# A change to a kernel

A Trainium2 kernel in raw Bass. Each change is traced through the code before it is run; then its result is given, and at the end why.

## The inputs

From the reference program:

~~~python
kernel_name = 'mk_vit_tower_postln_d1_tok_img256_r4_55465c'
~~~

The reference program's inputs, by name, type and shape:

~~~text
x: float32 [4, 1, 1024, 64]
L0_tok_d_gamma_batched: float32 [1024, 1024]
L0_tok_Wq: float32 [64, 64]
L0_tok_bq: float32 [64]
L0_tok_Wk: float32 [64, 64]
L0_tok_bk: float32 [64]
L0_tok_Wv: float32 [64, 64]
L0_tok_bv: float32 [64]
L0_tok_Wo: float32 [64, 64]
L0_tok_bo: float32 [64]
L0_tok_prelu_a: float32 []
L0_attn_W_in: float32 [64, 256]
L0_attn_b_in: float32 [256]
L0_attn_W_conv: float32 [128, 128]
L0_attn_b_conv: float32 [128]
L0_attn_A_log: float32 [128, 16]
L0_attn_W_bc: float32 [128, 32]
L0_attn_b_bc: float32 [32]
L0_attn_W_dt: float32 [128, 128]
L0_attn_b_dt: float32 [128]
L0_attn_W_out: float32 [128, 64]
L0_attn_b_out: float32 [64]
L0_ffn_route_id: int32 [64]
L0_ffn_Wi: float32 [128, 64]
L0_ffn_bi: float32 [128]
L0_ffn_Wr: float32 [2, 16, 128, 128]
L0_ffn_br: float32 [2, 16, 128]
L0_ffn_Ws: float32 [2, 1, 128, 128]
L0_ffn_bs: float32 [2, 1, 128]
L0_ffn_Wo: float32 [64, 128]
L0_ffn_bo: float32 [64]
~~~

## The kernel

This version passes the check below. Parts that the changes do not touch are left out, as marked.

~~~python
from contextlib import ExitStack
import concourse.bass as bass
from concourse import mybir
F32 = mybir.dt.float32
BF16 = mybir.dt.bfloat16
I32 = mybir.dt.int32
ALU = mybir.AluOpType
ACT = mybir.ActivationFunctionType
AX = mybir.AxisListType
P = 128
IMAGES = 4
T = 1024
D = 64
INNER = 128
STATES = 16
HID = 128
EXPERTS = 16
LAYERS = 2
HALF = T // 2
TILES = T // P
GROUPS = 64
GROUPS_IMG = GROUPS // IMAGES
GROUP = T // GROUPS_IMG
STEPS = STATES
EPS = 1e-5
USE_Q, USE_S, USE_CONV, USE_GATE, USE_BC, USE_DT = 0, 2, 18, 20, 22, 24
WORK_USES = 26
SCORES = []
for _count in (0, 2, 2, 2, 2, 2, 2, 2, 2, 0, 0, 0, 0, 0, 0, 0):
    _first = sum(len(x) for x in SCORES)
    SCORES.append(range(_first, _first + _count))
USE_YT, USE_OUT1, USE_X1, USE_H1, USE_F0, USE_L1, USE_L2, USE_OUT2 = 0, 2, 3, 4, 5, 7, 9, 11
TAIL_USES = 12
TAIL_SETUP = 2
EARLY, LATE = 0, 1
TAIL_AT = {
    (2, LATE): USE_YT, (3, LATE): USE_YT + 1, (4, LATE): USE_OUT1, (5, LATE): USE_X1, (9, LATE): USE_H1,
    (10, LATE): USE_F0, (11, LATE): USE_F0 + 1, (13, LATE): USE_L1, (14, LATE): USE_L1 + 1,
    (15, LATE): USE_L2, (16, LATE): USE_L2 + 1, (17, LATE): USE_OUT2,
}
LN_AT = (6, 18)
LAST_STEPS = LN_AT[1] + 4
PACK = [
    ("wqb", P), ("wkb", P), ("wvb", P), ("wo_tok", D), ("w_main_t", 2 * D), ("w_conv", INNER), ("b_main", 1),
    ("b_conv", 1), ("bo_tok", 1), ("prelu_a", 1), ("a_log", STATES),
    ("ident", P), ("w_gate", 2 * INNER), ("b_gate", 1), ("w_bc", 4 * 2 * STATES), ("b_bc", 1),
    ("w_dt", INNER), ("b_dt", 1), ("w_out", D), ("b_out", 1), ("w_i", HID), ("b_i", 1),
    ("w_o", D), ("b_o", D), ("b_r", LAYERS * HID), ("b_s", LAYERS), ("w_s", LAYERS * HID), ("expert", 1),
]
PACK_AT = {}
PACK_COLS = 0
# ... lines 52 to 54 left out
PACK_FIRST = PACK_AT["ident"][0]
def vit_layer(nc, xT, gammaT, packed, routed_w, route, out):
    with ExitStack() as ctx:
        def sb(name, shape, dt=F32):
            return ctx.enter_context(nc.sbuf_tensor(name, shape, dt))
        def ps(name, shape):
            return ctx.enter_context(nc.psum_tensor(name, shape, F32))
        def sem(name):
            return ctx.enter_context(nc.semaphore(name))
# ... lines 64 to 70 left out
        w_mc = sb("w_mc", [P, 2, INNER])
# ... lines 72 to 79 left out
        ln_s = sb("ln_s", [P, 5, TILES])
        x_in = sb("x_in", [P, T])
        qT = sb("qT", [P, T])
        sp_pos = sb("sp_pos", [P, T])
# ... lines 84 to 86 left out
        hT = sb("hT", [P, 2, HALF])
        bc = mixed[:, 0, :]
        xc = mixed[:, 1, :]
        gate = sb("gate", [P, 2, T])
        bc3 = sb("bc3", [P, 2, T], BF16)
        delta = sb("delta", [P, 2, T])
# ... lines 93 to 100 left out
        ln_x = sb("ln_x", [P, HALF])
        ln_q = sb("ln_q", [P, HALF])
# ... lines 103 to 109 left out
        work = ps("work", [P, T])
        acc_r = ps("acc_r", [P, HALF])
        tail = ps("tail", [P, HALF])
        c_dram = nc.dram_tensor("c_dram", (IMAGES, STATES, T), F32, kind="Internal").ap()
        def const(name, rows=P, row0=0):
            at, cols = PACK_AT[name]
            return pack[row0:row0 + rows, at:at + cols]
# ... lines 117 to 119 left out
        s_pack2 = sem("constants_loaded")
# ... lines 121 to 136 left out
        work_full = sem("work_full")
        work_read = sem("work_read")
        tail_full = sem("tail_full")
        tail_read = sem("tail_read")
# ... lines 141 to 143 left out
        prelu_part = sem("prelu_parts")
        h_ready = sem("h_ready")
        bc_hi = sem("bc_high_ready")
        bc_rest = sem("bc_rest_ready")
        bc_mid = sem("bc_middle_ready")
        bc_rest2 = sem("bc_rest2_ready")
        bc_split = sem("bc_split_ready")
        c_stored = sem("c_stored")
        sp_step = sem("softplus_steps")
        delta_ready = sem("delta_ready")
        u_ready = sem("u_ready")
        b_ready = sem("b_row_ready")
        decay_ready = sem("decay_ready")
        ub_ready = sem("ub_ready")
        scan_done = sem("scan_done")
        c_loaded = [sem(f"c_row_loaded_{i}") for i in range(4)]
        hc_ready = sem("hc_ready")
        hc_used = sem("hc_used")
        y_read = sem("y_read")
        ln_sum = sem("ln_sum")
        ln_cent = sem("ln_centred")
        ln_sq = sem("ln_squared")
        ln_var = sem("ln_variance")
        ln_std = sem("ln_variance_eps")
        ln_log = sem("ln_log_steps")
        ln_pow = sem("ln_scale_ready")
        ln_out = sem("ln_out")
        h1b_ready = sem("h1_with_bias")
        stored = sem("out_stored")
        PHASES = range(-1, IMAGES + 2)
        def last_steps(p, n):
            return [(b, m) for b, m in ((p - 2, n + STEPS), (p - 1, n)) if 0 <= b < IMAGES and m < LAST_STEPS]
        def step_of(p, n):
            head = p + 1 if p + 1 < IMAGES else None
            scan = p if 0 <= p < IMAGES else None
            return head, scan, last_steps(p, n), STEPS * p + n
        def work_use(image, use):
            return WORK_USES * image + use
        def tail_use(image, use):
            return TAIL_SETUP + TAIL_USES * image + use
        def tail_to_read(n, half_step):
            return TAIL_AT.get((n, EARLY) if half_step == LATE else (n - 1, LATE))
        def bcast(ap, shape):
            return ap.unsqueeze(2).broadcast_to(shape)
# ... lines 188 to 195 left out
            def load_c(k):
                b, n = k // STEPS, k % STEPS
                if n == 0:
                    sp.wait_ge(c_stored, 16 * (b + 1))
                if k >= 4:
                    sp.wait_ge(hc_ready, k - 3)
                sp.dma_start(c_row[:, k % 4, :], c_dram[b, n, :].partition_broadcast(P)).then_inc(c_loaded[k % 4], 16)
            def load_group(b, g):
                if b >= 1:
                    sp.wait_ge(tail_full, tail_use(b - 1, USE_L2 + g // 8) + 1)
                e = sp.value_load(route_x[0:1, GROUPS_IMG * b + g:GROUPS_IMG * b + g + 1],
                                  min_val=0, max_val=EXPERTS)
                sp.dma_start(group_w[:, g, :, :].unsqueeze(2), expert_w[:, :, bass.ds(e, 1), :])\
                    .then_inc(s_gw[g // 8], 16)
# ... lines 210 to 236 left out
        def _(pe):
# ... lines 238 to 243 left out
            def begin_work(image, use):
                if work_use(image, use) >= 2:
                    pe.wait_ge(work_read, work_use(image, use) - 1)
            def begin_tail(image, use):
                pe.wait_ge(tail_read, tail_use(image, use))
            def project(image, use, weights, moving):
                for i in range(2):
                    begin_work(image, use + i)
                    nc.tensor.matmul(work[:, i * HALF:(i + 1) * HALF], weights, moving[:, i * HALF:(i + 1) * HALF],
                                     start=True, stop=True).then_inc(work_full, 1)
            def states_in(k):
                b, n = k // STEPS, k % STEPS
                if n == 0:
                    pe.wait_ge(bc_split, b + 1)
                    if b == 0:
                        pe.wait_ge(s_sel, 1)
                if k:
                    pe.wait_ge(ub_ready, k)
                for i in range(2):
                    mm = nc.tensor.matmul(b_row[:, i * HALF:(i + 1) * HALF], sel[:, n, :],
                                          bc3[:, b % 2, i * HALF:(i + 1) * HALF], start=True, stop=True)
                mm.then_inc(b_ready, 1)
            def states_out(k):
                b, n = k // STEPS, k % STEPS
                pe.wait_ge(hc_ready, k + 1)
                if n == 0 and b:
                    pe.wait_ge(y_read, b)
                for c in range(TILES):
                    mm = nc.tensor.matmul(acc_y[:, c * P:(c + 1) * P], hc[:, k % 2, c * P:(c + 1) * P], ident,
                                          start=(n == 0 and c % 4 == 0), stop=(n == STATES - 1), is_transpose=True,
                                          skip_group_check=True)
                mm.then_inc(hc_used, 1)
            def queries(b):
                pe.wait_ge(s_x, 16 * (b + 1))
                if b == 0:
                    pe.wait_ge(s_ones, 2)
                    pe.wait_ge(s_wvo, 5)
                project(b, USE_Q, wqk[:, :], x_in)
            def values(b):
                if b:
                    pe.wait_ge(prelu_part, 2 * b)
                for c in range(TILES):
                    mm = nc.tensor.matmul(acc_r[:, c * D:(c + 1) * D], x_in[:, c * P:(c + 1) * P],
                                          wvo[:, :], start=True, stop=True)
                mm.then_inc(v_full, 1)
            def head_part(b, n):
                for unit in SCORES[n - 1] if n else ():
                    j = unit // 2
                    if unit % 2 == 0:
                        continue
                    pe.wait_ge(work_read, work_use(b, USE_S + unit) + 1)
                    if j == 0:
                        pe.wait_ge(v_ready, b + 1)
                    for i in range(2):
                        mm = nc.tensor.matmul(acc_r[D * i:D * i + D, :], v_sb[:, j, :],
                                              mixed[:, j % 2, i * HALF:(i + 1) * HALF],
                                              start=(j == 0), stop=(j == TILES - 1), skip_group_check=True)
                    mm.then_inc(gv_done, 1)
            def scores(b, n):
                for unit in SCORES[n + 1] if n + 1 < STEPS else ():
                    j, i = unit // 2, unit % 2
                    begin_work(b, USE_S + unit)
                    if unit == 0:
                        pe.wait_ge(work_read, work_use(b, USE_S))
                    nc.tensor.matmul(work[:, i * HALF:(i + 1) * HALF], x_in[:, j * P:(j + 1) * P],
                                     qT[:, i * HALF:(i + 1) * HALF], start=True, stop=True).then_inc(work_full, 1)
                if n in (11, 12):
                    head_projections(b, n, LATE)
            def head_projections(b, n, half_step):
                if n == 11:
                    if half_step == EARLY:
                        pe.wait_ge(h_ready, b + 1)
                        if b == 0:
                            pe.wait_ge(s_pack2, 16)
                    use, weights = ((USE_CONV, w_mc[:, :, :].rearrange("p i c -> p (i c)")),
                                    (USE_GATE, const("w_gate")))[half_step]
                    for i in range(2):
                        begin_work(b, use + i)
                        nc.tensor.matmul(work[:, i * HALF:(i + 1) * HALF], weights[:, i * INNER:(i + 1) * INNER],
                                         hT[:, b % 2, :], start=True, stop=True).then_inc(work_full, 1)
                if n == 12:
                    if half_step == EARLY:
                        pe.wait_ge(work_read, work_use(b, USE_CONV) + 2)
                        project(b, USE_BC, const("w_bc"), xc)
                    else:
                        project(b, USE_DT, const("w_dt"), xc)
            def last_part(b, n, half_step):
                use = TAIL_AT.get((n, half_step))
                if use is None:
                    return
                begin_tail(b, use)
                if use in (USE_YT, USE_YT + 1):
                    i = use - USE_YT
                    pe.wait_ge(y_read, b + 1)
                    for c in range(4 * i, 4 * i + 4):
                        mm = nc.tensor.transpose(tail[:, (c % 4) * P:(c % 4 + 1) * P], y_t[:, c * P:(c + 1) * P], ident)
                elif use == USE_OUT1:
                    pe.wait_ge(tail_read, tail_use(b, USE_YT) + 2)
                    for i in range(2):
                        mm = nc.tensor.matmul(tail[D * i:D * i + D, :], const("w_out"), yg[:, i * HALF:(i + 1) * HALF],
                                              start=True, stop=True, skip_group_check=True)
                elif use == USE_X1:
                    pe.wait_ge(tail_read, tail_use(b, USE_OUT1) + 1)
                    for c in range(TILES // 2):
                        mm = nc.tensor.transpose(tail[:, c * P:(c + 1) * P], yg[:, c * P:(c + 1) * P], ident)
                elif use == USE_H1:
                    pe.wait_ge(ln_out, 2 * b + 1)
                    for c in range(TILES // 2):
                        mm = nc.tensor.transpose(tail[:, c * P:(c + 1) * P], h1[:, c * P:(c + 1) * P], ident)
                elif use in (USE_F0, USE_F0 + 1):
                    i = use - USE_F0
                    mm = nc.tensor.matmul(tail[:, :], const("w_i", D, D * i), h1T[D * i:D * i + D, :],
                                          start=True, stop=True)
                elif use in (USE_L1, USE_L1 + 1, USE_L2, USE_L2 + 1):
                    layer, i = (use - USE_L1) // 2, (use - USE_L1) % 2
                    if layer == 0:
                        pe.wait_ge(s_gw[i], 16 * 8 * (b + 1))
                    for g in range(8 * i, 8 * i + 8):
                        mm = nc.tensor.matmul(tail[:, (g % 8) * GROUP:(g % 8 + 1) * GROUP], group_w[:, g, layer, :],
                                              f[:, g * GROUP:(g + 1) * GROUP], start=True, stop=True)
                elif use == USE_OUT2:
                    for c in range(TILES):
                        at = (2 * (c % 4) + c // 4) * D
                        mm = nc.tensor.matmul(tail[:, at:at + D], f[:, c * P:(c + 1) * P], const("w_o"),
                                              start=True, stop=True)
                mm.then_inc(tail_full, 1)
            queries(0)
            values(0)
            for p in PHASES:
                for n in range(STEPS):
                    head, scan, last, k = step_of(p, n)
                    if 0 <= k + 1 < STEPS * IMAGES:
                        states_in(k + 1)
                    for b, m in last:
                        last_part(b, m, EARLY)
                    if head is not None:
                        head_projections(head, n, EARLY)
                    if 0 <= k - 2 < STEPS * IMAGES:
                        states_out(k - 2)
                    if head is not None:
                        head_part(head, n)
                    for b, m in last:
                        last_part(b, m, LATE)
                    if head is not None:
                        scores(head, n)
                    if n == STEPS - 2 and p + 2 < IMAGES:
# ... lines 390 to 392 left out
                    if p == -1 and n == 13:
                        pe.wait_ge(s_rt, 2)
                        pe.wait_ge(tail_read, 1)
                        for layer in range(LAYERS):
                            mm = nc.tensor.matmul(tail[:, layer * GROUPS:(layer + 1) * GROUPS],
# ... lines 398 to 401 left out
        def _(act):
            act.dma_start(pack[:, 0:PACK_FIRST], packed[:, 0:PACK_FIRST]).then_inc(s_pack, 16)
            act.dma_start(pack[:, PACK_FIRST:], packed[:, PACK_FIRST:]).then_inc(s_pack2, 16)
            act.preload_act_table_set("natural_log_exp_and_others")
            act.dma_start(route_i[:, :], route.partition_broadcast(EXPERTS)).then_inc(s_route, 16)
            act.wait_ge(s_pack, 16)
            nc.scalar.activation(neg_a[:, :], const("a_log"), ACT.Exp).then_inc(s_ea, 1)
            def decay_of(k):
                b, n = k // STEPS, k % STEPS
                if n == 0:
                    act.wait_ge(delta_ready, b + 1)
                    if b == 0:
                        act.wait_ge(s_na, 1)
                if k >= 2:
                    act.wait_ge(scan_done, k - 1)
                nc.scalar.activation(decay[:, k % 2, :], delta[:, b % 2, :], ACT.Exp, scale=neg_a[:, n:n + 1])\
                    .then_inc(decay_ready, 1)
            def halves(b, use, dst, func, **kw):
                for i in range(2):
                    act.wait_ge(work_full, work_use(b, use + i) + 1)
                    nc.scalar.activation(dst[:, i * HALF:(i + 1) * HALF], work[:, i * HALF:(i + 1) * HALF], func, **kw)\
                        .then_inc(work_read, 1)
            def gates(b):
                if b >= 2:
                    act.wait_ge(tail_read, tail_use(b - 2, USE_YT + 1) + 1)
                halves(b, USE_GATE, gate[:, b % 2, :], ACT.Silu, bias=const("b_gate"))
                act.preload_act_table_set("natural_log_exp_and_others")
            def queries(b):
                if b:
                    act.wait_ge(bc_split, b)
                halves(b, USE_Q, qT, ACT.Copy)
            def head_part(b, n):
                if n == 0:
                    act.wait_ge(v_full, b + 1)
                    nc.scalar.activation(v_sb[:, :, :], acc_r[:, :].rearrange("p (c d) -> p c d", d=D), ACT.Copy)\
                        .then_inc(v_ready, 1)
                if n == 11:
                    if b == 0:
                        act.wait_ge(s_wvo, 5)
                        act.wait_ge(s_pack2, 16)
                    halves(b, USE_CONV, xc, ACT.Silu, bias=b_mc[:, :])
                if n == 12:
                    halves(b, USE_BC, bc, ACT.Identity, bias=const("b_bc"))
                    act.wait_ge(work_read, work_use(b, USE_BC) + 2)
                    if b >= 2:
                        act.wait_ge(b_ready, STEPS * (b - 1))
                    nc.scalar.activation(bc3[:, b % 2, :], bc, ACT.Copy).then_inc(bc_hi, 1)
                if n == 13:
                    act.wait_ge(bc_rest, b + 1)
                    nc.scalar.activation(bc3[D:P, b % 2, :], qT[D:P, :], ACT.Copy).then_inc(bc_mid, 1)
                    if b >= 2:
                        act.wait_ge(decay_ready, STEPS * (b - 1))
                    if b:
                        act.wait_ge(delta_ready, b)
                    for i in range(2):
                        act.wait_ge(work_full, work_use(b, USE_DT + i) + 1)
                        at = slice(i * HALF, (i + 1) * HALF)
                        nc.scalar.activation(delta[:, b % 2, at], work[:, at], ACT.Abs, bias=const("b_dt"))\
                            .then_inc(sp_step, 1)
                        nc.scalar.activation(sp_pos[:, at], work[:, at], ACT.Relu, bias=const("b_dt"))\
                            .then_inc(work_read, 1)
                    act.wait_ge(sp_step, 4 * b + 2)
                    nc.scalar.activation(delta[:, b % 2, :], delta[:, b % 2, :], ACT.Exp, scale=-1.0).then_inc(sp_step, 1)
                    act.wait_ge(sp_step, 4 * b + 3)
                    nc.scalar.activation(delta[:, b % 2, :], delta[:, b % 2, :], ACT.Ln, bias=1.0).then_inc(sp_step, 1)
            def last_part(b, n, half_step):
                if (n, half_step) == (1, LATE):
                    act.wait_ge(hc_used, STEPS * (b + 1))
                    nc.scalar.activation(y_t[:, :], acc_y[:, :], ACT.Copy).then_inc(y_read, 1)
                if half_step == EARLY and n - 2 in LN_AT:
                    count = 2 * b + LN_AT.index(n - 2)
                    act.wait_ge(ln_std, count + 1)
                    nc.scalar.activation(ln_s[:, 3, :], ln_s[:, 2, :], ACT.Ln).then_inc(ln_log, 1)
                    act.wait_ge(ln_log, 2 * count + 1)
                    nc.scalar.activation(ln_s[:, 3, :], ln_s[:, 3, :], ACT.Exp, scale=-0.5).then_inc(ln_log, 1)
                use = tail_to_read(n, half_step)
                if use == USE_H1:
                    act.wait_ge(tail_full, tail_use(b, use) + 1)
                    nc.scalar.activation(h1T, tail[:, :], ACT.Copy).then_inc(tail_read, 1)
                if use in (USE_F0, USE_F0 + 1):
                    i = use - USE_F0
                    act.wait_ge(tail_full, tail_use(b, use) + 1)
                    nc.scalar.activation(f[:, i * HALF:(i + 1) * HALF], tail[:, :], ACT.Relu, bias=const("b_i"))\
                        .then_inc(tail_read, 1)
                if use in (USE_L1, USE_L1 + 1, USE_L2, USE_L2 + 1):
                    layer, i = (use - USE_L1) // 2, (use - USE_L1) % 2
                    act.wait_ge(tail_full, tail_use(b, use) + 1)
                    for g in range(8 * i, 8 * i + 8):
                        op = nc.scalar.activation(f[:, g * GROUP:(g + 1) * GROUP],
                                                  tail[:, (g % 8) * GROUP:(g % 8 + 1) * GROUP], ACT.Relu,
                                                  bias=group_b[:, layer, GROUPS_IMG * b + g:GROUPS_IMG * b + g + 1])
                    op.then_inc(tail_read, 1)
            queries(0)
            for p in PHASES:
                for n in range(STEPS):
                    head, scan, last, k = step_of(p, n)
                    if head is not None and n == 12:
                        gates(head)
                    if 0 <= k + 1 < STEPS * IMAGES:
                        decay_of(k + 1)
                    if head is not None and n == 14:
                        act.wait_ge(bc_rest2, head + 1)
                        nc.scalar.activation(bc3[96:P, head % 2, :], qT[96:P, :], ACT.Copy).then_inc(bc_split, 1)
                    for b, m in last:
                        last_part(b, m, EARLY)
                    if head is not None:
                        head_part(head, n)
                    for b, m in last:
                        last_part(b, m, LATE)
                    if n == STEPS - 1 and p + 2 < IMAGES:
                        queries(p + 2)
        @block.gpsimd
        def _(pool):
            nc.gpsimd.memset(sel[:, :, :], 0.0).then_inc(s_sel0, 1)
            for i, lo in enumerate((0, 64, 96)):
                pool.wait_ge(s_sel0, i + 1)
                nc.gpsimd.affine_select(out=sel[:, :, :], in_=sel[:, :, :], compare_op=ALU.not_equal, fill=1.0,
                                        base=-lo, pattern=[[-1, STATES], [0, P]], channel_multiplier=1)\
                    .then_inc(s_sel if lo == 96 else s_sel0, 1)
            def combine_weights():
                pool.wait_ge(s_pack2, 16)
                for layer in range(LAYERS):
                    at = PACK_AT["w_s"][0] + layer * HID
                    nc.gpsimd.tensor_tensor(expert_w[:, layer, EXPERTS, :], pack[:, at:at + HID], ident, ALU.add)\
                        .then_inc(s_ws, 1)
                pool.wait_ge(s_ws, 2)
                pool.wait_ge(s_rw, 16)
                for layer in range(LAYERS):
                    w = expert_w[:, layer, 0:EXPERTS, :]
                    nc.gpsimd.tensor_tensor(w, w, expert_w[:, layer, EXPERTS, :].unsqueeze(1)
                                            .broadcast_to([P, EXPERTS, HID]), ALU.add).then_inc(s_cw, 1)
                pool.wait_ge(s_cw, 2)
                pool.sem_inc(s_cw, 1)
            def weigh(k):
                pool.wait_ge(scan_done, k + 1)
                pool.wait_ge(c_loaded[k % 4], 16 * (k // 4 + 1))
                if k >= 2:
                    pool.wait_ge(hc_used, k - 1)
                nc.gpsimd.tensor_tensor(hc[:, k % 2, :], h[:, k % 3, :], c_row[:, k % 4, :], ALU.mult)\
                    .then_inc(hc_ready, 1)
            def head_part(b, n):
                if n == 12:
                    pool.wait_ge(bc_hi, b + 1)
                    nc.gpsimd.tensor_tensor(qT[:, :], bc, bc3[:, b % 2, :], ALU.subtract).then_inc(bc_rest, 1)
                if n == 14:
                    pool.wait_ge(sp_step, 4 * b + 4)
                    pool.wait_ge(work_read, work_use(b, USE_DT) + 2)
                    nc.gpsimd.tensor_tensor(delta[:, b % 2, :], delta[:, b % 2, :], sp_pos[:, :], ALU.add)\
                        .then_inc(delta_ready, 1)
            def last_part(b, n):
                if n == LN_AT[0]:
                    pool.wait_ge(tail_read, tail_use(b, USE_X1) + 1)
                    if b:
                        pool.wait_ge(stored, 32 * b)
                    nc.gpsimd.tensor_tensor(ln_q[:, :], ln_x[:, :], ln_x[:, :], ALU.mult).then_inc(ln_sq, 1)
                if n == 10:
                    pool.wait_ge(ln_out, 2 * b + 1)
                    if b:
                        pool.wait_ge(tail_read, tail_use(b - 1, USE_OUT2) + 1)
                    nc.gpsimd.tensor_tensor(h1b[:, :].rearrange("p (c d) -> p c d", d=D),
                                            h1[:, :].rearrange("p (c d) -> p c d", d=D),
                                            const("b_o").unsqueeze(1).broadcast_to([P, TILES, D]), ALU.add)\
                        .then_inc(h1b_ready, 1)
                if n == LN_AT[1]:
                    pool.wait_ge(ln_cent, b + 1)
                    if b:
                        pool.wait_ge(stored, 32 * b)
                    nc.gpsimd.tensor_tensor(ln_q[:, :], ln_x[:, :], ln_x[:, :], ALU.mult).then_inc(ln_sq, 1)
                if n - 2 in LN_AT:
                    count = 2 * b + LN_AT.index(n - 2)
                    v, r, t = ln_s[:, 2, :], ln_s[:, 3, :], ln_s[:, 4, :]
                    pool.wait_ge(ln_log, 2 * count + 2)
                    nc.gpsimd.tensor_tensor(t, r, r, ALU.mult).then_inc(ln_pow, 1)
                    pool.wait_ge(ln_pow, 4 * count + 1)
                    nc.gpsimd.tensor_tensor(t, t, v, ALU.mult).then_inc(ln_pow, 1)
                    pool.wait_ge(ln_pow, 4 * count + 2)
                    nc.gpsimd.tensor_scalar(t, t, -0.5, 1.5, ALU.mult, ALU.add).then_inc(ln_pow, 1)
                    pool.wait_ge(ln_pow, 4 * count + 3)
                    nc.gpsimd.tensor_tensor(r, r, t, ALU.mult).then_inc(ln_pow, 1)
            for p in PHASES:
                for n in range(STEPS):
                    head, scan, last, k = step_of(p, n)
                    if 0 <= k - 1 < STEPS * IMAGES:
                        weigh(k - 1)
                    if head is not None:
                        head_part(head, n)
                    for b, m in last:
                        last_part(b, m)
# ... lines 590 to 592 left out
        def _(dve):
            nc.vector.memset(x_in[D:P, :], 0.0).then_inc(s_ones, 1)
            nc.vector.memset(w_mc[:, :, :], 0.0).then_inc(s_mc0, 1)
            dve.wait_ge(s_ones, 1)
            nc.vector.memset(x_in[D:D + 1, :], 1.0).then_inc(s_ones, 1)
# ... lines 598 to 602 left out
            for i in range(2):
                nc.vector.tensor_copy(w_mc[D * i:D * i + D, i, :], tail[D * i:D * i + D, 192:192 + INNER])\
                    .then_inc(s_wvo, 1)
            nc.vector.tensor_tensor(b_mc[:, :], tail[:, 320:321], const("b_conv"), ALU.add).then_inc(s_wvo, 1)
            dve.wait_ge(s_wvo, 5)
            dve.sem_inc(tail_read, 1)
            dve.wait_ge(s_ea, 1)
            nc.vector.tensor_scalar(neg_a[:, :], neg_a[:, :], -1.0, None, ALU.mult).then_inc(s_na, 1)
            def routes():
                dve.wait_ge(s_route, 16)
                dve.wait_ge(s_pack2, 16)
                nc.vector.tensor_copy(route_f[:, :], route_i[:, :]).then_inc(s_rt, 1)
                dve.wait_ge(s_rt, 1)
# ... lines 616 to 619 left out
                nc.vector.scalar_tensor_tensor(out=route_ok[:, 1, :], in0=route_f[0:1, :], scalar=float(EXPERTS - 1),
                                               in1=route_ok[:, 0, :], op0=ALU.is_le, op1=ALU.mult).then_inc(s_rt, 1)
                dve.wait_ge(s_rt, 4)
                nc.vector.scalar_tensor_tensor(out=route_ok[:, 0, :], in0=route_f[0:1, :], scalar=float(EXPERTS),
# ... lines 624 to 628 left out
            def group_bias():
                dve.wait_ge(tail_full, 2)
                for layer in range(LAYERS):
                    at = PACK_AT["b_s"][0] + layer
                    op = nc.vector.tensor_scalar(group_b[:, layer, :], tail[:, layer * GROUPS:(layer + 1) * GROUPS],
                                                 pack[:, at:at + 1], None, ALU.add)
                op.then_inc(tail_read, 1)
            def drive(k):
                b, n = k // STEPS, k % STEPS
                if n == 0:
                    dve.wait_ge(u_ready, b + 1)
                dve.wait_ge(b_ready, k + 1)
                if k >= 2:
                    dve.wait_ge(scan_done, k - 1)
                nc.vector.tensor_tensor(ub[:, k % 2, :], u[:, b % 2, :], b_row[:, :], ALU.mult).then_inc(ub_ready, 1)
            def scan_step(k):
                dve.wait_ge(ub_ready, k + 1)
                dve.wait_ge(decay_ready, k + 1)
                if k >= 3:
                    dve.wait_ge(hc_ready, k - 2)
                nc.vector.tensor_tensor_scan(h[:, k % 3, :], decay[:, k % 2, :], ub[:, k % 2, :], 0.0,
                                             ALU.mult, ALU.add).then_inc(scan_done, 1)
            def head_part(b, n):
                for unit in SCORES[n]:
                    j, i = unit // 2, unit % 2
                    at = slice(i * HALF, (i + 1) * HALF)
                    if b == 0:
                        dve.wait_ge(s_gam[j], 16)
                    dve.wait_ge(work_full, work_use(b, USE_S + unit) + 1)
                    if b and unit == 0:
                        dve.wait_ge(bc_rest, b)
# ... lines 660 to 664 left out
                    nc.vector.tensor_tensor(mixed[:, j % 2, at], gam[:, j, at], work[:, at], ALU.mult)\
                        .then_inc(work_read, 1)
            def prelu(b):
                dve.wait_ge(gv_done, TILES * (b + 1))
                for i, op in enumerate((ALU.min, ALU.max)):
                    nc.vector.tensor_scalar(pre[:, i, :], acc_r[:, :], const("bo_tok"), 0.0, ALU.add, op)\
                        .then_inc(prelu_part, 1)
                dve.wait_ge(prelu_part, 2 * b + 2)
                if b >= 2:
                    dve.wait_ge(tail_read, tail_use(b - 2, USE_OUT1) + 1)
                nc.vector.scalar_tensor_tensor(out=hT[:, b % 2, :], in0=pre[:, 0, :], scalar=const("prelu_a"),
                                               in1=pre[:, 1, :], op0=ALU.mult, op1=ALU.add).then_inc(h_ready, 1)
            def rows(ap):
                return ap.rearrange("p (c d) -> p c d", d=D)
            def norm(count, part, dst, src=None):
                x3 = rows(ln_x[:, :])
                if part == 0:
                    nc.vector.tensor_reduce(ln_s[:, 0, :], src, AX.X, ALU.add).then_inc(ln_sum, 1)
                    dve.wait_ge(ln_sum, count + 1)
                    nc.vector.scalar_tensor_tensor(out=x3, in0=bcast(ln_s[:, 0, :], [P, TILES, D]), scalar=-1.0 / D,
                                                   in1=src, op0=ALU.mult, op1=ALU.add)\
                        .then_inc(tail_read if count % 2 == 0 else ln_cent, 1)
                if part == 1:
                    dve.wait_ge(ln_sq, count + 1)
                    nc.vector.tensor_reduce(ln_s[:, 1, :], rows(ln_q[:, :]), AX.X, ALU.add).then_inc(ln_var, 1)
                    dve.wait_ge(ln_var, count + 1)
                    nc.vector.tensor_scalar(ln_s[:, 2, :], ln_s[:, 1, :], 1.0 / D, EPS, ALU.mult, ALU.add)\
                        .then_inc(ln_std, 1)
                if part == 2:
                    dve.wait_ge(ln_pow, 4 * (count + 1))
                    nc.vector.tensor_tensor(dst, x3, bcast(ln_s[:, 3, :], [P, TILES, D]), ALU.mult).then_inc(ln_out, 1)
            def last_part(b, n, half_step):
                use = tail_to_read(n, half_step)
                if use in (USE_YT, USE_YT + 1):
                    at = slice((use - USE_YT) * HALF, (use - USE_YT + 1) * HALF)
                    dve.wait_ge(tail_full, tail_use(b, use) + 1)
                    dve.wait_ge(work_read, work_use(b, USE_GATE) + 2)
                    nc.vector.tensor_tensor(yg[:, at], gate[:, b % 2, at], tail[:, :], ALU.mult).then_inc(tail_read, 1)
                if use == USE_OUT1:
                    dve.wait_ge(tail_full, tail_use(b, use) + 1)
                    nc.vector.scalar_tensor_tensor(out=yg[:, 0:HALF], in0=tail[:, :], scalar=const("b_out"),
                                                   in1=hT[:, b % 2, :], op0=ALU.add, op1=ALU.add).then_inc(tail_read, 1)
                if use == USE_X1:
                    dve.wait_ge(tail_full, tail_use(b, use) + 1)
                    norm(2 * b, 0, None, rows(tail[:, :]))
                if use == USE_OUT2:
                    dve.wait_ge(tail_full, tail_use(b, use) + 1)
                    dve.wait_ge(h1b_ready, b + 1)
                    nc.vector.tensor_tensor(ln_x[:, :], tail[:, :], h1b[:, :], ALU.add).then_inc(tail_read, 1)
                    dve.wait_ge(tail_read, tail_use(b, use) + 1)
                    norm(2 * b + 1, 0, None, rows(ln_x[:, :]))
                if (n, half_step) == (LN_AT[0] + 1, LATE):
                    norm(2 * b, 1, None)
                if (n, half_step) == (LN_AT[0] + 3, EARLY):
                    if b:
                        dve.wait_ge(h1b_ready, b)
                    norm(2 * b, 2, rows(h1[:, :]))
                if (n, half_step) == (LN_AT[1] + 1, LATE):
                    norm(2 * b + 1, 1, None)
                if (n, half_step) == (LN_AT[1] + 3, EARLY):
                    norm(2 * b + 1, 2, rows(res[:, :]))
            for p in PHASES:
                for n in range(STEPS):
                    head, scan, last, k = step_of(p, n)
                    if scan is not None:
                        drive(k)
                    if head is not None and n == 10:
                        prelu(head)
                    for b, m in last:
                        last_part(b, m, EARLY)
                    if head is not None:
                        head_part(head, n)
                    if scan is not None:
                        scan_step(k)
                    for b, m in last:
                        last_part(b, m, LATE)
                    if head is not None and n == 13:
                        dve.wait_ge(bc_mid, head + 1)
                        nc.vector.tensor_tensor(qT[96:P, :], qT[96:P, :], bc3[96:P, head % 2, :], ALU.subtract)\
                            .then_inc(bc_rest2, 1)
                    if head is not None and n == 15:
                        dve.wait_ge(delta_ready, head + 1)
                        nc.vector.tensor_tensor(u[:, head % 2, :], delta[:, head % 2, :], xc, ALU.mult)\
                            .then_inc(u_ready, 1)
                    if p == -1 and n == 1:
                        routes()
                    if p == -1 and n == 13:
                        group_bias()
def kernel(**inputs):
# ... lines 754 to 761 left out
    def place(name, value, row0=0, col0=0):
        at = PACK_AT[name][0] + col0
        packed[row0:row0 + value.shape[0], at:at + value.shape[1]] = value
# ... lines 765 to 804 left out
    args = [nc.dram_tensor(name, v.shape, mybir.dt.from_np(v.dtype), kind="ExternalInput").ap()
            for name, v in arrays.items()]
    out = nc.dram_tensor("out", (IMAGES, T, D), F32, kind="ExternalOutput").ap()
# ... lines 808 to 811 left out
~~~

## The check

Each version is built for the chip and then run in the instruction-level simulator with its race detector on. The run must end, and the outputs must be finite and agree with the reference within bounds. A version can fail by a data race, a semaphore race, a deadlock, NaN or inf, wrong values, a read of memory that it has not written, or a refusal by the build. The simulator fills memory that was never written with NaN and refuses most reads of bytes that still belong to an earlier tile.

## Change 1, to the kernel above

~~~diff
--- before.py
+++ after.py
@@ -150,6 +150,7 @@
         bc_split = sem("bc_split_ready")
         c_stored = sem("c_stored")
         sp_step = sem("softplus_steps")
+        sp_pos_ready = sem("softplus_positive_ready")
         delta_ready = sem("delta_ready")
         u_ready = sem("u_ready")
         b_ready = sem("b_row_ready")
@@ -441,7 +442,6 @@
                         act.wait_ge(s_pack2, 16)
                     halves(b, USE_CONV, xc, ACT.Silu, bias=b_mc[:, :])
                 if n == 12:
-                    halves(b, USE_BC, bc, ACT.Identity, bias=const("b_bc"))
                     act.wait_ge(work_read, work_use(b, USE_BC) + 2)
                     if b >= 2:
                         act.wait_ge(b_ready, STEPS * (b - 1))
@@ -451,23 +451,27 @@
                     nc.scalar.activation(bc3[D:P, b % 2, :], qT[D:P, :], ACT.Copy).then_inc(bc_mid, 1)
                     if b >= 2:
                         act.wait_ge(decay_ready, STEPS * (b - 1))
-                    if b:
-                        act.wait_ge(delta_ready, b)
                     for i in range(2):
-                        act.wait_ge(work_full, work_use(b, USE_DT + i) + 1)
+                        act.wait_ge(sp_pos_ready, 2 * b + i + 1)
                         at = slice(i * HALF, (i + 1) * HALF)
                         nc.scalar.activation(delta[:, b % 2, at], work[:, at], ACT.Abs, bias=const("b_dt"))\
-                            .then_inc(sp_step, 1)
-                        nc.scalar.activation(sp_pos[:, at], work[:, at], ACT.Relu, bias=const("b_dt"))\
                             .then_inc(work_read, 1)
-                    act.wait_ge(sp_step, 4 * b + 2)
+                    act.wait_ge(work_read, work_use(b, USE_DT) + 2)
                     nc.scalar.activation(delta[:, b % 2, :], delta[:, b % 2, :], ACT.Exp, scale=-1.0).then_inc(sp_step, 1)
-                    act.wait_ge(sp_step, 4 * b + 3)
+                    act.wait_ge(sp_step, 2 * b + 1)
                     nc.scalar.activation(delta[:, b % 2, :], delta[:, b % 2, :], ACT.Ln, bias=1.0).then_inc(sp_step, 1)
             def last_part(b, n, half_step):
                 if (n, half_step) == (1, LATE):
                     act.wait_ge(hc_used, STEPS * (b + 1))
                     nc.scalar.activation(y_t[:, :], acc_y[:, :], ACT.Copy).then_inc(y_read, 1)
+                if half_step == LATE and n in LN_AT:
+                    if n == LN_AT[0]:
+                        act.wait_ge(tail_read, tail_use(b, USE_X1) + 1)
+                    else:
+                        act.wait_ge(ln_cent, b + 1)
+                    if b:
+                        act.wait_ge(stored, 32 * b)
+                    nc.scalar.activation(ln_q[:, :], ln_x[:, :], ACT.Square).then_inc(ln_sq, 1)
                 if half_step == EARLY and n - 2 in LN_AT:
                     count = 2 * b + LN_AT.index(n - 2)
                     act.wait_ge(ln_std, count + 1)
@@ -543,17 +547,15 @@
                 if n == 12:
                     pool.wait_ge(bc_hi, b + 1)
                     nc.gpsimd.tensor_tensor(qT[:, :], bc, bc3[:, b % 2, :], ALU.subtract).then_inc(bc_rest, 1)
+                if n == 13:
+                    pool.wait_ge(bc_mid, b + 1)
+                    nc.gpsimd.tensor_tensor(qT[:, :], qT[:, :], bc3[:, b % 2, :], ALU.subtract).then_inc(bc_rest2, 1)
                 if n == 14:
-                    pool.wait_ge(sp_step, 4 * b + 4)
-                    pool.wait_ge(work_read, work_use(b, USE_DT) + 2)
+                    pool.wait_ge(sp_step, 2 * b + 2)
+                    pool.wait_ge(sp_pos_ready, 2 * b + 2)
                     nc.gpsimd.tensor_tensor(delta[:, b % 2, :], delta[:, b % 2, :], sp_pos[:, :], ALU.add)\
                         .then_inc(delta_ready, 1)
             def last_part(b, n):
-                if n == LN_AT[0]:
-                    pool.wait_ge(tail_read, tail_use(b, USE_X1) + 1)
-                    if b:
-                        pool.wait_ge(stored, 32 * b)
-                    nc.gpsimd.tensor_tensor(ln_q[:, :], ln_x[:, :], ln_x[:, :], ALU.mult).then_inc(ln_sq, 1)
                 if n == 10:
                     pool.wait_ge(ln_out, 2 * b + 1)
                     if b:
@@ -562,22 +564,6 @@
                                             h1[:, :].rearrange("p (c d) -> p c d", d=D),
                                             const("b_o").unsqueeze(1).broadcast_to([P, TILES, D]), ALU.add)\
                         .then_inc(h1b_ready, 1)
-                if n == LN_AT[1]:
-                    pool.wait_ge(ln_cent, b + 1)
-                    if b:
-                        pool.wait_ge(stored, 32 * b)
-                    nc.gpsimd.tensor_tensor(ln_q[:, :], ln_x[:, :], ln_x[:, :], ALU.mult).then_inc(ln_sq, 1)
-                if n - 2 in LN_AT:
-                    count = 2 * b + LN_AT.index(n - 2)
-                    v, r, t = ln_s[:, 2, :], ln_s[:, 3, :], ln_s[:, 4, :]
-                    pool.wait_ge(ln_log, 2 * count + 2)
-                    nc.gpsimd.tensor_tensor(t, r, r, ALU.mult).then_inc(ln_pow, 1)
-                    pool.wait_ge(ln_pow, 4 * count + 1)
-                    nc.gpsimd.tensor_tensor(t, t, v, ALU.mult).then_inc(ln_pow, 1)
-                    pool.wait_ge(ln_pow, 4 * count + 2)
-                    nc.gpsimd.tensor_scalar(t, t, -0.5, 1.5, ALU.mult, ALU.add).then_inc(ln_pow, 1)
-                    pool.wait_ge(ln_pow, 4 * count + 3)
-                    nc.gpsimd.tensor_tensor(r, r, t, ALU.mult).then_inc(ln_pow, 1)
             for p in PHASES:
                 for n in range(STEPS):
                     head, scan, last, k = step_of(p, n)
@@ -674,6 +660,19 @@
                     dve.wait_ge(tail_read, tail_use(b - 2, USE_OUT1) + 1)
                 nc.vector.scalar_tensor_tensor(out=hT[:, b % 2, :], in0=pre[:, 0, :], scalar=const("prelu_a"),
                                                in1=pre[:, 1, :], op0=ALU.mult, op1=ALU.add).then_inc(h_ready, 1)
+            def states(b):
+                for i in range(2):
+                    dve.wait_ge(work_full, work_use(b, USE_BC + i) + 1)
+                    at = slice(i * HALF, (i + 1) * HALF)
+                    nc.vector.tensor_scalar(bc[:, at], work[:, at], const("b_bc"), None, ALU.add).then_inc(work_read, 1)
+            def step_sizes(b):
+                if b:
+                    dve.wait_ge(delta_ready, b)
+                for i in range(2):
+                    dve.wait_ge(work_full, work_use(b, USE_DT + i) + 1)
+                    at = slice(i * HALF, (i + 1) * HALF)
+                    nc.vector.tensor_scalar(sp_pos[:, at], work[:, at], const("b_dt"), 0.0, ALU.add, ALU.max)\
+                        .then_inc(sp_pos_ready, 1)
             def rows(ap):
                 return ap.rearrange("p (c d) -> p c d", d=D)
             def norm(count, part, dst, src=None):
@@ -691,7 +690,16 @@
                     nc.vector.tensor_scalar(ln_s[:, 2, :], ln_s[:, 1, :], 1.0 / D, EPS, ALU.mult, ALU.add)\
                         .then_inc(ln_std, 1)
                 if part == 2:
-                    dve.wait_ge(ln_pow, 4 * (count + 1))
+                    v, r, t = ln_s[:, 2, :], ln_s[:, 3, :], ln_s[:, 4, :]
+                    dve.wait_ge(ln_log, 2 * count + 2)
+                    nc.vector.tensor_tensor(t, r, r, ALU.mult).then_inc(ln_pow, 1)
+                    dve.wait_ge(ln_pow, 3 * count + 1)
+                    nc.vector.scalar_tensor_tensor(out=t, in0=t, scalar=-0.5, in1=v, op0=ALU.mult, op1=ALU.mult)\
+                        .then_inc(ln_pow, 1)
+                    dve.wait_ge(ln_pow, 3 * count + 2)
+                    nc.vector.scalar_tensor_tensor(out=r, in0=t, scalar=1.5, in1=r, op0=ALU.add, op1=ALU.mult)\
+                        .then_inc(ln_pow, 1)
+                    dve.wait_ge(ln_pow, 3 * count + 3)
                     nc.vector.tensor_tensor(dst, x3, bcast(ln_s[:, 3, :], [P, TILES, D]), ALU.mult).then_inc(ln_out, 1)
             def last_part(b, n, half_step):
                 use = tail_to_read(n, half_step)
@@ -730,6 +738,8 @@
                         drive(k)
                     if head is not None and n == 10:
                         prelu(head)
+                    if head is not None and n == 13:
+                        step_sizes(head)
                     for b, m in last:
                         last_part(b, m, EARLY)
                     if head is not None:
@@ -738,10 +748,8 @@
                         scan_step(k)
                     for b, m in last:
                         last_part(b, m, LATE)
-                    if head is not None and n == 13:
-                        dve.wait_ge(bc_mid, head + 1)
-                        nc.vector.tensor_tensor(qT[96:P, :], qT[96:P, :], bc3[96:P, head % 2, :], ALU.subtract)\
-                            .then_inc(bc_rest2, 1)
+                    if head is not None and n == 12:
+                        states(head)
                     if head is not None and n == 15:
                         dve.wait_ge(delta_ready, head + 1)
                         nc.vector.tensor_tensor(u[:, head % 2, :], delta[:, head % 2, :], xc, ALU.mult)\
~~~

### Trace

1. The hunks in order:
- A new semaphore `sp_pos_ready` is made.
- ACT step 12 loses `halves(b, USE_BC, bc, ...)`, and its `work_read` wait stays.
- ACT step 13 loses the Relu into `sp_pos` and the `delta_ready` wait. Abs now waits on `sp_pos_ready` and increments `work_read`. `sp_step` falls from 4 to 2 per image.
- ACT gains a Square of `ln_x` into `ln_q`, incrementing `ln_sq`.
- Pool gains a full-height subtract on `qT` at step 13 (`bc_rest2`); of its step 14 waits the one on `sp_step` is renumbered and the one on `work_read` becomes one on `sp_pos_ready`.
- Pool loses the two squares and the four-instruction `ln_pow` chain.
- DVE gains `states` (work banks into `bc`, `work_read`) and `step_sizes` (work banks into `sp_pos`, `sp_pos_ready`).
- `norm` part 2 takes a three-instruction `ln_pow` chain.
- DVE calls `step_sizes` early in step 13 and `states` at the end of step 12, and drops its own `bc_rest2` subtract.

2. `sp_pos_ready` counts for image b: `step_sizes` adds 2, ACT waits for `2 * b + i + 1`, and Pool for `2 * b + 2`. For b=0 these are 1, 2 and 2; for b=3 they are 7, 8 and 8. DVE alone increments it. The counts agree.

3. `sp_step`: Exp makes it 2b+1, Ln makes it 2b+2, and Pool waits for 2b+2. For b=3 that is 7, 8 and 8. ACT alone increments it.

4. Does moving the BC reader keep `work_read` meaningful? For image 0 the uses are CONV 18 and 19, GATE 20 and 21, BC 22 and 23, DT 24 and 25. PE guards each with `pe.wait_ge(work_read, work_use(image, use) - 1)`. Use u therefore needs u-1 increments, taken to mean that uses 0 to u-2 have been read. Even uses lie in columns 0 to 511 of `work` and odd uses in columns 512 to 1023, which are two banks.
- That meaning holds only if the increments arrive in use order.
- Before the change ACT read 18 through 25 in its own program order. Now GATE is read by ACT (`gates`) and BC by DVE (`states`).

5. By hand for image 0, phase -1. PE at step 11 late issues GATE0 (use 20) and GATE1 (use 21). At step 12 early it passes `work_use(b, USE_CONV) + 2` = 20. `begin_work` for BC0 then waits for `work_read` 21, meaning GATE0 has been read. GATE1's read need not be done. BC0 goes into bank 0 and `work_full` becomes 23.
- DVE in `states` waits only `dve.wait_ge(work_full, work_use(b, USE_BC + i) + 1)`, which is 23, then reads bank 0 and increments `work_read`.
- ACT waits for `work_full` 22, reads GATE1 from bank 1 and increments `work_read`.
- Nothing orders these two reads: DVE's chain goes back through BC0 to GATE0's read only.

6. What waits on the value they share? `begin_work` for BC1 (use 23) waits for `work_read` 22. Either ACT's GATE1 increment or DVE's BC0 increment can supply the 22nd. If DVE supplies it, PE writes BC1 into bank 1 while ACT still reads GATE1 there. The Trainium skill's page on the big picture says that the engines run in parallel and synchronize only through semaphores. The usual timing may let ACT finish first, but no wait makes it so.

7. Could an earlier wait close it? On DVE in phase -1 there is no scan and no last part, `SCORES[12]` is empty, and `prelu` at step 10 precedes GATE. On PE no wait for 22 by a separate route stands between GATE1 and BC1. ACT's `act.wait_ge(work_read, work_use(b, USE_BC) + 2)` comes after `gates` and holds ACT only. The question stays open, and it recurs for images 1 to 3.

8. How did the kernel handle its other change of reader? From Q (ACT) to scores (DVE), `if unit == 0: pe.wait_ge(work_read, work_use(b, USE_S))` makes both Q reads finish before unit 0 is written. From scores to CONV, `h_ready` stands behind `gv_done`, which stands behind all score reads. Both are closed; GATE to BC has no such line.

9. From BC to DT: DT0 waits for 23 and DT1 for 24. ACT has waited for 24 at step 12 before any Abs, so both BC reads precede ACT's DT increments. That handover is ordered.

10. The DT banks are read twice. DVE reads first, ACT's Abs follows on `sp_pos_ready`, and only Abs increments `work_read`, so PE cannot refill early. ACT's Abs on half 0 and DVE on half 1 use different banks. The write of `sp_pos` waits `delta_ready` b, which covers Pool's earlier read. Abs overwriting `delta` needs the older `u` read done: the new `sp_pos_ready` comes from a later DVE instruction behind DVE's `delta_ready` wait and older work in its FIFO, and b >= 2 keeps `decay_ready`.

11. Can the new order hang? ACT at step 12 has issued `gates` and `decay_of(k + 1)` before waiting for 24, so `scan_step(k)` on DVE has its decay and `states` is reached. Pool's step 12 needs `bc_hi`, which ACT gives after 24. Pool's step 13 needs `bc_mid`, and ACT's step 14 needs `bc_rest2`; each is supplied in turn. No cycle.

12. Pool's full `qT` subtract: rows 96 to 127 get the value used by ACT's step 14 copy. Rows 64 to 95 were already copied, as `bc_mid` orders, and rows 0 to 63 have no later reader before `queries` rewrites `qT` behind `bc_split`. Values hold.

13. Square: ACT waits for the X1 `tail_read` or for `ln_cent`, plus `stored`. DVE's part 1 waits `ln_sq` count+1 in the next step, after ACT's late part. `ln_pow` is 3 per count: waits 1, 2 and 3 for count 0, 22, 23 and 24 for count 7. The algebra r·(1.5 − 0.5·r²·v) is unchanged. The operands are legal, with one PSUM tensor input at most in each new DVE instruction.

14. Weighing: steps 5 to 7 leave one fault, `work_read` incremented by ACT (GATE1) and DVE (BC0) without order while PE waits for 22. Its first form is a wait that different increments can meet; the overwrite of bank 1 follows from it on some schedules. The unordered increments are present in every run, at the first image's step 12. The forecast is a semaphore race, with a data race on the bank next in likelihood.

Verdict before the run: it fails with a semaphore race (chance of passing: 8 in 100).

### Result

The version failed with a semaphore race.

~~~text
SemaphoreRace: DVE (I-3656) increments semaphore 127:work_read from 22 to 23 and is not ordered after PE (I-1383)'s wait for it >= 22, which can be met by Activation (I-2776) (incremented it to 22) and also by this update: on hardware the wait may pass after either.
~~~

## Trying a fix

Steps 5 and 6 found this: DVE's 22-to-23 increment is BC0 in `states`; Activation's increment to 22 is GATE1; PE's wait >= 22 is `begin_work` for BC1. DVE must wait for 22 before BC0's read, ordering its increment after GATE1's for every image.

~~~diff
--- before.py
+++ after.py
@@ -662,4 +662,5 @@
                                                in1=pre[:, 1, :], op0=ALU.mult, op1=ALU.add).then_inc(h_ready, 1)
             def states(b):
+                dve.wait_ge(work_read, work_use(b, USE_GATE) + 2)
                 for i in range(2):
                     dve.wait_ge(work_full, work_use(b, USE_BC + i) + 1)
~~~

With `work_use(b, USE_GATE) + 2`, 22 for image 0, DVE increments only after both gate reads, so PE's 22 means GATE1 was read and bank 1 is free. ACT runs `gates` at the start of step 12, before it needs anything from `states`, so no cycle appears. The counts of `work_read` stay. The remaining risk is a second fault in the softplus, `qT` or norm moves, or in an unprinted user of `work_read`; the printed handovers look ordered. Chance of passing: 86 in 100.

The patched version passed the check.

The run confirms that DVE's wait in `states` closes the fault; the patched version was not run on a chip. It is a cure: either BC read can raise `work_read` only after both GATE reads. DVE's read of the first BC half can no longer overlap ACT's read of GATE's second half. The softplus, `qT` and norm hunks passed together with it, but no run tested one of them alone. A wait on PE for the same count before BC0, like the `unit == 0` line before the scores, would by the printed code give the order too; it was not run.

## Why change 1 failed

The rule is in the message: a wait that either of two unordered increments can meet may pass after either. An increment that a wait did not count is safe when it is ordered after the wait, or after the increments that the wait counted. Before the change ACT read GATE and BC both, so its own program order gave the second. A chip can be harmed (not run): PE could write bank 1 while ACT reads GATE there, which the Trainium skill's PSUM page describes as a `PSUM_COLLISION` error with wrong read data.

The trace in hindsight. The forecast was right; steps 4 to 6 decided it, and they hold.

Step 7 left the doubt open, and the message settles it for image 0: nothing orders DVE's increment after PE's wait. That the fault recurs for images 1 to 3 was not shown by a run of its own, but the same lines serve every image, and the patched wait covers them all.

The bank overwrite that steps 6 and 14 name comes from the same missing order. The patched version does not have it, because PE's 22 there implies that ACT has read GATE's second half. Steps 9 to 13, on the handover to DT, the double DT read, the waits, the `qT` subtract and the new `ln_pow` chain, concern parts that the patched version keeps, and its pass agrees with them.

To carry over. When a read that increments a shared counting semaphore moves to another engine, list every increment that could supply each waited-for value. Where two engines can supply it, look for an order that makes the new reader's increment follow either the wait itself or the increments that the wait is meant to count.
